# A change to a kernel

A Trainium2 kernel in raw Bass. Each change is traced through the code before it is run; then its result is given, and at the end why.

## The inputs

The reference program's inputs, by name, type and shape:

~~~text
x: float32 [128, 64, 256]
cond_1024: float32 [128, 256]
L0_cond_Wx: float32 [256, 256]
L0_cond_Wh: float32 [256, 256]
L0_cond_b: float32 [256]
L1_cond_weight: float32 [1, 256, 256, 1]
L2_cond_Wz: float32 [512, 256]
L2_cond_bz: float32 [256]
L2_cond_Wr: float32 [512, 256]
L2_cond_br: float32 [256]
L2_cond_Wh: float32 [512, 256]
L2_cond_bh: float32 [256]
L2_cond_Wp: float32 [256, 256]
L2_cond_bp: float32 [256]
L3_cond_w_W: float32 [512, 512]
L3_cond_w_b: float32 [512]
L3_cond_wx_W: float32 [256, 256]
L3_cond_wx_b: float32 [256]
L3_cond_wh_W: float32 [256, 256]
L3_cond_wh_b: float32 [256]
~~~

## The kernel

This version passes the check below. Parts that the changes do not touch are left out, as marked.

~~~python
import concourse.bass as bass
from concourse import mybir
from concourse.alu_op_type import AluOpType as ALU
from contextlib import ExitStack
F32 = mybir.dt.float32
F16 = mybir.dt.float16
I32 = mybir.dt.int32
ACT = mybir.ActivationFunctionType
AX = mybir.AxisListType.X
P = 128
D = 256
KC = D // P
UNROLL = 4
class Count:
    def __init__(self, eng, first):
        self.eng, self.first, self.known = eng, first, {}
    def __call__(self, k):
        if isinstance(self.first, int):
            return self.first + k
        if k not in self.known:
            self.known[k] = self.eng.snap(self.first + k)
        return self.known[k]
def build_kernel(nc, a, out):
    B, T, _ = a["x"].shape
    L = T * D // D
    assert B == P and T % UNROLL == 0 and a["x"].shape[2] == D
    GROUPS = T // UNROLL
    W_EXP, A_EXP = 14, 9
    CW = KC * D
    Z0, R0, C0, G0, P0, MX0, MH0, CHUNKS = 0, 2, 4, 6, 10, 11, 12, 14
    XMAX, HMAX = CHUNKS, CHUNKS + 1
    SZ, SR, SC, SG, SP, SM, SA = range(7)
    NS = 7
    ctx = ExitStack()
    with ctx:
        def sb(name, shape, dt=F32):
            return ctx.enter_context(nc.sbuf_tensor(name, shape, dt))
        def sem(name):
            return ctx.enter_context(nc.semaphore(name))
        X = sb("X", [P, T * D])
        X_il = X[:, :].rearrange("p (i l) -> p i l", l=L)
        stage = sb("stage", [P, 2, D])
# ... lines 43 to 48 stand in the diff
        wx0 = sb("wx0", [P, KC, D])
        wh0 = sb("wh0", [P, KC, D])
        b0 = sb("b0", [P, KC])
        h0T = sb("h0T", [P, 2, KC, B])
        w1 = sb("w1", [P, KC, D])
# ... lines 54 to 60 stand in the diff
        ey = sb("ey", [P, 2, D])
        eyT = sb("eyT", [P, 2, KC, B])
        mod = sb("mod", [P, 2, D])
        W = sb("W", [P, CHUNKS * CW])
        W_hi = sb("W_hi", [P, CHUNKS * CW], F16)
        W_lo = sb("W_lo", [P, CHUNKS * CW], F16)
        bz = sb("bz", [P, KC])
        br = sb("br", [P, KC])
        bc = sb("bc", [P, KC])
        bp = sb("bp", [P, KC])
        bg = sb("bg", [P, 2 * KC])
        bx = sb("bx", [P, KC])
        bm = sb("bm", [P, KC])
        bm_s = sb("bm_s", [P, KC])
        xmax = sb("xmax", [P, T])
        peak = sb("peak", [P, CHUNKS + 2])
        peak_all = sb("peak_all", [P, CHUNKS + 2])
        top = sb("top", [P, NS])
        power = sb("power", [P, NS])
        scale = sb("scale", [P, NS])
        undo = sb("undo", [P, NS])
        undo_sum = sb("undo_sum", [P, NS])
        scale_m = sb("scale_m", [P, 1])
        chunk_scale = sb("chunk_scale", [P, CHUNKS])
# ... lines 85 to 95 left out
        zc = sb("zc", [P, KC * B])
        h2 = sb("h2", [P, 2, KC * B])
        h2p = sb("h2p", [P, KC * B])
# ... lines 99 to 114 left out
        h3_lo = sb("h3_lo", [P, KC * B], F16)
        x4T = sb("x4T", [P, 2, KC * B])
        banks = [ctx.enter_context(nc.psum_tensor(f"bank{i}", [P, 512], F32)) for i in range(8)]
        pre = banks[0:2]
        tin = banks[2:4]
        tout = banks[4:6]
        setup_ps = banks[6:8]
        mod_ps = banks[4:6]
# ... lines 123 to 129 stand in the diff
        ident_ready = sem("ident_ready")
        pad_ready = sem("pad_ready")
        ones_ready = sem("ones_ready")
        staged = sem("staged")
        x_transposed = sem("x_transposed")
        xT_ready = sem("xT_ready")
        cond_transposed = sem("cond_transposed")
        condT_ready = sem("condT_ready")
        rnn_sum = sem("rnn_sum")
        rnn_h = [sem(f"rnn_h{k}") for k in range(KC)]
        h_transposed = sem("h_transposed")
        x1_ready = sem("x1_ready")
# ... lines 142 to 148 stand in the diff
        scales_ready = sem("scales_ready")
        w_scaled = sem("w_scaled")
        w_hi_ready = sem("w_hi_ready")
        w_lo_ready = sem("w_lo_ready")
        ey_ready = sem("ey_ready")
        e_transposed = sem("e_transposed")
        eyT_ready = sem("eyT_ready")
        mod_sum = sem("mod_sum")
# ... lines 157 to 190 left out
        mem_ready = sem("mem_ready")
        m_ready = sem("m_ready")
        oh_ready = sem("oh_ready")
        om_ready = sem("om_ready")
        h3_ready = sem("h3_ready")
        h3_hi_ready = sem("h3_hi_ready")
        h3_split = sem("h3_split")
        x4_ready = sem("x4_ready")
# ... lines 199 to 205 stand in the diff
        @block.sync
        def _(sp):
            GC = UNROLL * D
# ... lines 209 to 215 stand in the diff
            sp.dma_start(ov[:, 0:GC], X[:, 0:GC]).then_inc(stored, 16)
            with sp.Fori(1, GROUPS) as g:
                sp.wait_ge(x4_nat, g * UNROLL + UNROLL)
                sp.dma_start(ov[:, bass.ds(g * GC, GC)], X[:, bass.ds(g * GC, GC)]).then_inc(stored, 16)
            sp.wait_ge(stored, 16 * GROUPS)
        @block.gpsimd
        def _(pool):
            pool.memset(ident[:, :], 0.0).then_inc(ident_zero, 1)
            pool.memset(W[:, (CHUNKS - 1) * CW:], 0.0).then_inc(pad_ready, 1)
            pool.memset(ones[:, :], 1.0).then_inc(ones_ready, 1)
            pool.wait_ge(ident_zero, 1)
            pool.affine_select(out=ident[:, :], in_=ident[:, :], compare_op=ALU.not_equal, fill=1.0,
                               base=0, pattern=[[-1, P]], channel_multiplier=1).then_inc(ident_ready, 1)
            def rnn(t, j, n, pos):
                if valid(t, 3):
                    s = (j + 3) % 2
                    if t is None or t + 3 >= 2:
                        pool.wait_ge(x_transposed, n(2))
                    if (j + 3) % UNROLL == 0:
                        if t is None:
                            pool.wait_ge(x_loaded, (pos + 3) * (16 // UNROLL) + 16)
                        else:
                            pool.wait_ge(x_loaded, 16 * ((t + 3) // UNROLL + 1))
                    pool.tensor_tensor(stage[:, s, :], X[:, bass.ds((pos + 3) * D, D)], ones[:, :],
                                       ALU.mult).then_inc(staged, 1)
            pool.wait_ge(ones_ready, 1)
            for t in range(-3, UNROLL):
                rnn(t, t % UNROLL, lambda k, t=t: t + k, t)
            with pool.Fori(1, GROUPS - 1) as i:
# ... lines 245 to 255 stand in the diff
                        pool.wait_ge(e_transposed, n(1))
# ... lines 257 to 265 stand in the diff
                    modulate(None, j, lambda k, j=j: base(j + k), i * UNROLL + j)
            for t in range(T - UNROLL, T):
                modulate(t, t % UNROLL, lambda k, t=t: t + k, t)
            def bring(pos, ahead, slot, freed):
                if freed is not None:
                    pool.wait_ge(x2_transposed, freed)
                pool.tensor_tensor(stage[:, slot % 2, :], X[:, bass.ds((pos + ahead) * D, D)], ones[:, :],
                                   ALU.mult).then_inc(staged2, 1)
            def gates(t, j, n, pos):
                if valid(t):
                    h = h2p[:, :] if j == 0 and (t is None or t > 0) else h2[:, (j + 1) % 2, :]
                    pool.wait_ge(z_ready, n(1))
                    pool.tensor_tensor(zh[:, :], zT[:, :], h, ALU.mult).then_inc(zh_ready, 1)
                    pool.wait_ge(zh_ready, n(1))
                    pool.tensor_tensor(keep[:, :], h, zh[:, :], ALU.subtract).then_inc(keep_ready, 1)
                if valid(t, -2):
# ... lines 282 to 284 left out
                    pool.tensor_tensor(x4T[:, j % 2, :], x3T[:, (j + 2) % UNROLL, :], h3[:, j % 2, :],
                                       ALU.add).then_inc(x4_ready, 1)
                if valid(t):
                    pool.wait_ge(h2_ready, n(1))
                    pool.tensor_tensor(x3T[:, j, :], x2T[:, j % 2, :], h2[:, j % 2, :], ALU.add
                                       ).then_inc(x3_ready, 1)
                    pool.wait_ge(x3_hi_ready, n(1))
                    pool.tensor_tensor(x3_lo[:, :], x3T[:, j, :], x3_hi[:, :], ALU.subtract
                                       ).then_inc(x3_split, 1)
                if valid(t, -1):
                    pool.wait_ge(out_ready, n(0))
                    pool.tensor_tensor(oh[:, :], outT[:, :], h3[:, j % 2, :], ALU.mult)
                    pool.tensor_scalar(one_o[:, :], outT[:, :], -1.0, 1.0, ALU.mult, ALU.add
                                       ).then_inc(oh_ready, 1)
# ... lines 299 to 305 stand in the diff
                base = Count(pool, i * UNROLL)
                for j in range(UNROLL):
                    gates(None, j, lambda k, j=j: base(j + k), i * UNROLL + j)
            for t in range(T - UNROLL, T + 3):
# ... lines 310 to 347 stand in the diff
                    rnn(None, j, lambda k, j=j: base(j + k), i * UNROLL + j)
            for t in range(T - UNROLL, T):
                rnn(t, t % UNROLL, lambda k, t=t: t + k, t)
            def modulate(t, j, n, pos):
                if valid(t, 2):
                    act.wait_ge(e_transposed, n(3))
                    nc.scalar.activation(eyT[:, j % 2, :, :].rearrange("p c b -> p (c b)"),
                                         tin[j % 2][:, 0:KC * B], ACT.Copy).then_inc(eyT_ready, 1)
            for t in range(-2, UNROLL):
                modulate(t, t % UNROLL, lambda k, t=t: t + k, t)
            act.wait_ge(scales_ready, 1)
            act.wait_ge(weights_loaded, 16 * 14)
            with act.Fori(1, GROUPS - 1) as i:
                base = Count(act, i * UNROLL)
                done = act.snap(i)
                for j in range(UNROLL):
                    modulate(None, j, lambda k, j=j: base(j + k), i * UNROLL + j)
                    chunk = W[:, bass.ds(i * CW - CW, CW)]
                    if j == 0:
                        nc.scalar.activation(chunk, chunk, ACT.Copy,
                                             scale=chunk_scale[:, bass.ds(i - 1, 1)]).then_inc(w_scaled, 1)
                    if j == 2:
                        act.wait_ge(w_scaled, done)
                        nc.scalar.activation(W_hi[:, bass.ds(i * CW - CW, CW)], chunk, ACT.Copy
# ... lines 372 to 377 stand in the diff
                                                bias=b[:, f:f + 1], scale=undo_sum[:, column:column + 1])
                last.then_inc(ready, 1)
            def gates(t, j, n, pos):
                if valid(t):
                    act.wait_ge(r_sum, n(1))
                    gate(rT, R_ps, ACT.Sigmoid, SR, br, r_ready)
                if valid(t):
                    act.wait_ge(z_sum, n(1))
                    gate(zT, Z_ps, ACT.Sigmoid, SZ, bz, z_ready)
                if valid(t, 1):
# ... lines 388 to 390 left out
                    nc.scalar.activation(x2T[:, (j + 1) % 2, :], XIN_ps[:, 0:KC * B], ACT.Copy,
                                         scale=scale[:, SA:SA + 1]).then_inc(x2T_ready, 1)
                if valid(t, -3):
                    act.wait_ge(x4_transposed, n(-2))
                    nc.scalar.activation(X[:, bass.ds((pos - 3) * D, D)], XOUT_ps[:, 0:D], ACT.Copy,
                                         scale=undo[:, SA:SA + 1]).then_inc(x4_nat, 1)
                if valid(t):
                    act.wait_ge(c_sum, n(1))
                    gate(cT, C_ps, ACT.Tanh, SC, bc, c_ready)
                if valid(t, -1):
                    act.wait_ge(hid_sum, n(0))
                    gate(hidT, HID_ps, ACT.Sigmoid, SG, bg, hid_ready)
                    act.wait_ge(out_sum, n(0))
                    gate(outT, OUT_ps, ACT.Sigmoid, SG, bg[:, KC:], out_ready)
                if valid(t) and j == UNROLL - 1 and (t is None or t < T - 1):
                    act.wait_ge(p_sum, (pos + 1) // UNROLL if t is not None else group(pos))
                    gate(pT, P_ps, ACT.Tanh, SP, bp, p_ready)
                if valid(t, -1):
                    act.wait_ge(mem_ready, n(0))
                    gate(mT, mem, ACT.Tanh, SM, bx, m_ready)
# ... lines 411 to 413 left out
            with act.Fori(1, GROUPS - 1) as i:
                base = Count(act, i * UNROLL)
                nth = act.snap(i + 1)
                group = lambda pos: nth
                for j in range(UNROLL):
                    gates(None, j, lambda k, j=j: base(j + k), i * UNROLL + j)
            for t in range(T - UNROLL, T + 3):
# ... lines 421 to 434 stand in the diff
                    nc.vector.tensor_tensor(x1, tout[(j + 1) % 2][:, 0:D], x1, ALU.add).then_inc(x1_ready, 1)
                if valid(t, -2):
# ... lines 437 to 469 stand in the diff
                base = Count(dve, i * UNROLL)
                for j in range(UNROLL):
# ... lines 472 to 507 stand in the diff
                    if t is None or t >= 2:
                        dve.wait_ge(x2_nat, n(-1))
                    nc.vector.tensor_tensor(mod[:, j % 2, :], mod_ps[j % 2][:, 0:D], gain[:, :], ALU.mult
                                            ).then_inc(mod_ready, 1)
                if valid(t, -1):
                    dve.wait_ge(mod_ready, n(0))
                    x2 = X_il[:, :, bass.ds(pos - 1, 1)]
# ... lines 515 to 520 stand in the diff
                for j in range(UNROLL):
                    modulate(None, j, lambda k, j=j: base(j + k), i * UNROLL + j)
# ... lines 523 to 528 stand in the diff
            link(last)
            nc.vector.tensor_copy(h2_hi[:, :], h2[:, 1, :])
            nc.vector.tensor_copy(h3_hi[:, :], h3[:, 1, :]).then_inc(h3_hi_ready, 1)
# ... lines 532 to 541 stand in the diff
                    dve.wait_ge(r_ready, n(1))
                    nc.vector.tensor_tensor(rh[:, :], rT[:, :], h, ALU.mult).then_inc(rh_ready, 1)
                if valid(t, -2):
                    dve.wait_ge(m_ready, n(-1))
                    dve.wait_ge(oh_ready, n(-1))
                    nc.vector.scalar_tensor_tensor(om[:, :], mT[:, :], scale[:, SA:SA + 1], one_o[:, :],
                                                   ALU.mult, ALU.mult).then_inc(om_ready, 1)
                if valid(t):
                    dve.wait_ge(rh_ready, n(1))
                    nc.vector.tensor_copy(rh_hi[:, :], rh[:, :]).then_inc(rh_hi_ready, 1)
                if valid(t, -2):
                    dve.wait_ge(om_ready, n(-1))
                    nc.vector.tensor_tensor(h3[:, j % 2, :], om[:, :], oh[:, :], ALU.add).then_inc(h3_ready, 1)
# ... lines 555 to 574 left out
                if valid(t):
                    dve.wait_ge(c_ready, n(1))
                    nc.vector.scalar_tensor_tensor(zc[:, :], cT[:, :], scale[:, SA:SA + 1], zT[:, :],
                                                   ALU.mult, ALU.mult).then_inc(zc_ready, 1)
                    dve.wait_ge(keep_ready, n(1))
                    dve.wait_ge(zc_ready, n(1))
                    nc.vector.tensor_tensor(h2[:, j % 2, :], zc[:, :], keep[:, :], ALU.add).then_inc(h2_ready, 1)
                    if t is None or t < T - 1:
# ... lines 583 to 590 left out
                if valid(t, -1):
                    dve.wait_ge(mem_sum, n(0))
                    dve.wait_ge(hid_ready, n(0))
                    for f in range(KC):
                        at = slice(f * B, (f + 1) * B)
                        last = nc.vector.scalar_tensor_tensor(mem_h[:, at], M_ps[:, KC * B + f * B:KC * B + (f + 1) * B],
                                                              bm_s[:, f:f + 1], hidT[:, at], ALU.add, ALU.mult)
                    last.then_inc(mem_h_ready, 1)
                    dve.wait_ge(mem_h_ready, n(0))
                    nc.vector.tensor_tensor(mem[:, :], M_ps[:, 0:KC * B], mem_h[:, :], ALU.add
                                            ).then_inc(mem_ready, 1)
                if valid(t) and j == UNROLL - 1 and (t is None or t < T - 1):
                    dve.wait_ge(p_ready, nth(t, pos))
                    nc.vector.tensor_scalar(h2_hi[:, :], pT[:, :], scale[:, SA:SA + 1], None, ALU.mult
                                            ).then_inc(h2_hi_ready, 1)
                    nc.vector.tensor_scalar(h2p[:, :], pT[:, :], scale[:, SA:SA + 1], None, ALU.mult)
                    dve.wait_ge(h2_hi_ready, pairs(t, j, pos, 1))
                    nc.vector.scalar_tensor_tensor(h2_lo[:, :], pT[:, :], scale[:, SA:SA + 1], h2_hi[:, :],
                                                   ALU.mult, ALU.subtract).then_inc(h2_next, 1)
            known = {}
            def nth(t, pos):
                return (t + 1) // UNROLL if t is not None else known["nth"]
# ... lines 613 to 620 left out
            with dve.Fori(1, GROUPS - 1) as i:
# ... lines 622 to 624 left out
                known["nth"] = dve.snap(i + 1)
                for j in range(UNROLL):
                    gates(None, j, lambda k, j=j: base(j + k), i * UNROLL + j)
            for t in range(T - UNROLL, T + 3):
                gates(t, t % UNROLL, lambda k, t=t: t + k, t)
        @block.tensor
        def _(pe):
            def mm(dst, lhsT, rhs, start=False):
                return nc.tensor.matmul(dst, lhsT, rhs, start=start, stop=True, skip_group_check=True)
            def transposed(dst, src):
# ... lines 635 to 648 stand in the diff
                            h = h0T[:, (j + 1) % 2, k, :]
                        for f in range(KC):
# ... lines 651 to 656 stand in the diff
                            mm(pre[(j + 1) % 2][:, f * B:(f + 1) * B], wx0[:, k, f * P:(f + 1) * P],
                               xT[:, (j + 1) % 2, k, :], start=(k == 0 and f == 0))
                if valid(t, 2):
                    pe.wait_ge(staged, n(3))
# ... lines 661 to 666 stand in the diff
                            pe.wait_ge(rnn_h[k], T)
                    if t is None or t >= 3:
# ... lines 669 to 682 stand in the diff
            last.then_inc(norm_sum, 1)
            with pe.Fori(1, GROUPS - 1) as i:
                base = Count(pe, i * UNROLL)
                for j in range(UNROLL):
                    rnn(None, j, lambda k, j=j: base(j + k), i * UNROLL + j)
            for t in range(T - UNROLL, T + 1):
                rnn(t, t % UNROLL, lambda k, t=t: t + k, t)
            def modulate(t, j, n, pos):
                if valid(t):
                    pe.wait_ge(eyT_ready, n(1))
                    if t is None or t >= 2:
                        pe.wait_ge(mod_ready, n(-1))
                    for k in range(KC):
                        last = mm(mod_ps[j % 2][:, 0:D], eyT[:, j % 2, k, :], w1T[:, k, :], start=(k == 0))
                    last.then_inc(mod_sum, 1)
                if valid(t, 2):
                    pe.wait_ge(ey_ready, n(3))
                    if t is None or t >= 0:
                        pe.wait_ge(eyT_ready, n(1))
                    transposed(tin[j % 2], ey[:, j % 2, :]).then_inc(e_transposed, 1)
            for t in range(-2, UNROLL):
                modulate(t, t % UNROLL, lambda k, t=t: t + k, t)
            with pe.Fori(1, GROUPS - 1) as i:
                base = Count(pe, i * UNROLL)
                for j in range(UNROLL):
                    modulate(None, j, lambda k, j=j: base(j + k), i * UNROLL + j)
            for t in range(T - UNROLL, T):
                modulate(t, t % UNROLL, lambda k, t=t: t + k, t)
            def product(dst, w_at, x_hi, x_lo, begins=False):
                for k in range(KC):
                    for f in range(KC):
                        c, at = w_at(k, f), slice(k * B, (k + 1) * B)
                        for w, x in ((W_hi, x_hi), (W_hi, x_lo), (W_lo, x_hi)):
                            last = mm(dst[:, f * B:(f + 1) * B], w[:, c:c + P], x[:, at], begins)
                            begins = False
                return last
            def high_part(dst, w_at, x_hi):
                for k in range(KC):
                    for f in range(KC):
                        for w in (W_hi, W_lo):
                            mm(dst[:, f * B:(f + 1) * B], w[:, w_at(k, f):w_at(k, f) + P], x_hi[:, k * B:(k + 1) * B])
            def low_part(dst, w_at, x_lo):
                for k in range(KC):
                    for f in range(KC):
                        last = mm(dst[:, f * B:(f + 1) * B], W_hi[:, w_at(k, f):w_at(k, f) + P],
                                  x_lo[:, k * B:(k + 1) * B])
                return last
            def block_at(chunk):
                return lambda k, f: chunk * CW + k * D + f * P
            def fused_at(half, part):
                return lambda k, f: (G0 + 2 * half + k) * CW + part * D + f * P
            def memory_of_x(t, n):
# ... lines 735 to 737 left out
                product(M_ps, block_at(MX0), x3_hi, x3_lo, True)
            def gates(t, j, n, pos):
                if valid(t, -1) and j == 0:
                    memory_of_x(t, n)
                if valid(t):
                    pe.wait_ge(h2_next, n(1))
                    product(R_ps, block_at(R0 + 1), h2_hi, h2_lo).then_inc(r_sum, 1)
                    product(Z_ps, block_at(Z0 + 1), h2_hi, h2_lo).then_inc(z_sum, 1)
# ... lines 746 to 754 left out
                if valid(t, 2):
# ... lines 756 to 758 left out
                    if j == 0 and (t is None or t > 0):
                        pe.wait_ge(p_ready, nth(t, j))
                    transposed(XIN_ps, stage[:, j % 2, :]).then_inc(x2_transposed, 1)
                if valid(t):
                    pe.wait_ge(rh_hi_ready, n(1))
                    high_part(C_ps, block_at(C0 + 1), rh_hi)
                    pe.wait_ge(rh_split, n(1))
                    low_part(C_ps, block_at(C0 + 1), rh_lo).then_inc(c_sum, 1)
                if valid(t, -1):
# ... lines 768 to 771 left out
                    product(M_ps[:, KC * B:], block_at(MH0), h3_hi, h3_lo).then_inc(mem_sum, 1)
# ... lines 773 to 778 left out
                if valid(t, 1):
# ... lines 780 to 782 left out
                    product(Z_ps, block_at(Z0), x2_hi, x2_lo, True)
                if valid(t) and j == UNROLL - 1 and (t is None or t < T - 1):
                    pe.wait_ge(h2_split_p, nth(t, j))
                    product(P_ps, block_at(P0), h2_hi, h2_lo, True).then_inc(p_sum, 1)
                if valid(t, 1):
                    if t is None or t >= 0:
                        pe.wait_ge(c_ready, n(1))
                    product(C_ps, block_at(C0), x2_hi, x2_lo, True)
                    if t is None or t >= 0:
                        pe.wait_ge(r_ready, n(1))
                    product(R_ps, block_at(R0), x2_hi, x2_lo, True)
            known = {}
            def nth(t, j):
                return (t + 1) // UNROLL if t is not None else known["nth" if j else "before"]
            pe.wait_ge(w_lo_ready, CHUNKS)
# ... lines 798 to 800 left out
            with pe.Fori(1, GROUPS - 1) as i:
                base = Count(pe, i * UNROLL)
                known["nth"], known["before"] = pe.snap(i + 1), pe.snap(i)
                for j in range(UNROLL):
                    gates(None, j, lambda k, j=j: base(j + k), i * UNROLL + j)
            for t in range(T - UNROLL, T + 3):
                gates(t, t % UNROLL, lambda k, t=t: t + k, t)
_INS = ["x", "cond_1024", "L0_cond_Wx", "L0_cond_Wh", "L0_cond_b", "L1_cond_weight", "L2_cond_Wz", "L2_cond_bz",
        "L2_cond_Wr", "L2_cond_br", "L2_cond_Wh", "L2_cond_bh", "L2_cond_Wp", "L2_cond_bp", "L3_cond_w_W",
        "L3_cond_w_b", "L3_cond_wx_W", "L3_cond_wx_b", "L3_cond_wh_W", "L3_cond_wh_b"]
def kernel(**inputs):
# ... lines 812 to 816 left out
    for name in _INS:
        arr = np.ascontiguousarray(inputs[name])
        arrays[f"in_{name}"] = arr
        aps[name] = nc.dram_tensor(f"in_{name}", arr.shape, mybir.dt.from_np(arr.dtype), kind="ExternalInput").ap()
    out = nc.dram_tensor("out_x", arrays["in_x"].shape, F32, kind="ExternalOutput").ap()
# ... lines 822 to 824 left out
~~~

## The check

Each version is built for the chip and then run in the instruction-level simulator with its race detector on. The run must end, and the outputs must be finite and agree with the reference within bounds. A version can fail by a data race, a semaphore race, a deadlock, NaN or inf, wrong values, a read of memory that it has not written, or a refusal by the build. The simulator fills memory that was never written with NaN and refuses most reads of bytes that still belong to an earlier tile. The race detector takes semaphore waits and drains, with what follows from them, as order. Queue order serves between TensorE's matmuls and transposes, except in the row-tile case below; on another engine it does not order a compute instruction's write after an earlier compute instruction's read, whatever the distance. It also counts as data races, when nothing orders them, two engines on one PSUM bank and 32-partition quadrant, reads included; two matmuls from different row tiles of one tiling mode into one bank and quadrant; and two Pool instructions in which different Q7 cores both read or both write the same 16 partitions, the cores being counted from each operand's start partition. A wait on an engine's compute instruction covers its earlier compute instructions. Most reads of SBUF or PSUM bytes last written under another tensor's name are refused, padding included.

## Change 1, to the kernel above

~~~diff
--- before.py
+++ after.py
@@ -43,6 +43,7 @@
         xT = sb("xT", [P, 2, KC, B])
         ident = sb("ident", [P, P])
         ones = sb("ones", [P, D])
+        warm = sb("warm", [P, 1])
         cond = sb("cond", [P, D])
         condT = sb("condT", [P, KC, B])
         condT2 = sb("condT2", [P, KC, B])
@@ -54,7 +55,6 @@
         w1T = sb("w1T", [P, KC, D])
         w1T2 = sb("w1T2", [P, KC, D])
         norm_v = sb("norm_v", [P, D])
-        norm_s = sb("norm_s", [P, D])
         norm_r = sb("norm_r", [P, D])
         norm_q = sb("norm_q", [P, D])
         gain = sb("gain", [P, D])
@@ -123,7 +123,10 @@
         R_ps, Z_ps, C_ps, HID_ps, OUT_ps, M_ps, XIN_ps, XOUT_ps = banks
         P_ps = XIN_ps[:, KC * B:]
         x_loaded = sem("x_loaded")
-        small_loaded = sem("small_loaded")
+        wx_loaded = sem("wx_loaded")
+        cond_loaded = sem("cond_loaded")
+        wh_loaded = sem("wh_loaded")
+        b0_loaded = sem("b0_loaded")
         w1_loaded = sem("w1_loaded")
         weights_loaded = sem("weights_loaded")
         ident_zero = sem("ident_zero")
@@ -142,7 +145,6 @@
         w1_transposed = sem("w1_transposed")
         w1T_ready = sem("w1T_ready")
         norm_sum = sem("norm_sum")
-        norm_root = sem("norm_root")
         setup_step = sem("setup_step")
         peaks_ready = sem("peaks_ready")
         peaks_shared = sem("peaks_shared")
@@ -199,7 +201,6 @@
         x4_transposed = sem("x4_transposed")
         x4_nat = sem("x4_nat")
         stored = sem("stored")
-        state_ready = sem("state_ready")
         def valid(t, off=0):
             return t is None or 0 <= t + off < T
         block = ctx.enter_context(nc.Block())
@@ -209,7 +210,19 @@
             xv = a["x"].rearrange("b t d -> b (t d)")
             ov = out.rearrange("b t d -> b (t d)")
             sp.dma_start(X[:, 0:GC], xv[:, 0:GC]).then_inc(x_loaded, 16)
-            with sp.Fori(1, GROUPS) as g:
+            sp.wait_ge(x_loaded, 16)
+            sp.dma_start(X[:, GC:2 * GC], xv[:, GC:2 * GC]).then_inc(x_loaded, 16)
+            for first, name, n in ((Z0, "L2_cond_Wz", 2), (R0, "L2_cond_Wr", 2), (C0, "L2_cond_Wh", 2),
+                                   (G0, "L3_cond_w_W", 4), (P0, "L2_cond_Wp", 1), (MX0, "L3_cond_wx_W", 1),
+                                   (MH0, "L3_cond_wh_W", 1)):
+                src = a[name].rearrange("(c p) n -> p c n", p=P)
+                sp.dma_start(W[:, first * CW:(first + n) * CW].rearrange("p (c n) -> p c n", n=src.shape[2]),
+                             src).then_inc(weights_loaded, 16)
+            for dst, name in ((bz, "L2_cond_bz"), (br, "L2_cond_br"), (bc, "L2_cond_bh"), (bp, "L2_cond_bp"),
+                              (bg, "L3_cond_w_b"), (bx, "L3_cond_wx_b"), (bm, "L3_cond_wh_b")):
+                sp.dma_start(dst[:, :], a[name].rearrange("(c p) -> p c", p=P),
+                             allow_slow_non_contiguous=True).then_inc(weights_loaded, 16)
+            with sp.Fori(2, GROUPS) as g:
                 sp.wait_ge(x_loaded, g * 16)
                 sp.dma_start(X[:, bass.ds(g * GC, GC)], xv[:, bass.ds(g * GC, GC)]).then_inc(x_loaded, 16)
             sp.wait_ge(x4_nat, UNROLL)
@@ -245,11 +258,12 @@
                 base = Count(pool, i * UNROLL)
                 for j in range(UNROLL):
                     rnn(None, j, lambda k, j=j: base(j + k), i * UNROLL + j)
-            for t in range(T - UNROLL, T):
-                rnn(t, t % UNROLL, lambda k, t=t: t + k, t)
-            pool.wait_ge(peaks_ready, 1)
-            pool.partition_all_reduce(peak_all[:, :], peak[:, :], P, bass.bass_isa.ReduceOp.max
-                                      ).then_inc(peaks_shared, 1)
+            def share_peaks(nth, first, end):
+                pool.wait_ge(peaks_ready, nth)
+                pool.partition_all_reduce(peak_all[:, first:end], peak[:, first:end], P,
+                                          bass.bass_isa.ReduceOp.max).then_inc(peaks_shared, 1)
+            rnn(T - UNROLL, 0, lambda k: T - UNROLL + k, T - UNROLL)
+            share_peaks(1, 0, CHUNKS)
             def modulate(t, j, n, pos):
                 if valid(t, 2):
                     if t is None or t >= 0:
@@ -257,9 +271,10 @@
                     pool.tensor_tensor(ey[:, j % 2, :], X_il[:, :, bass.ds(pos + 2, 1)], cond[:, :],
                                        ALU.mult).then_inc(ey_ready, 1)
             pool.wait_ge(x1_ready, T)
-            pool.wait_ge(small_loaded, 64)
+            pool.wait_ge(cond_loaded, 16)
             for t in range(-2, UNROLL):
                 modulate(t, t % UNROLL, lambda k, t=t: t + k, t)
+            share_peaks(2, CHUNKS, CHUNKS + 2)
             with pool.Fori(1, GROUPS - 1) as i:
                 base = Count(pool, i * UNROLL)
                 for j in range(UNROLL):
@@ -299,7 +314,6 @@
                 if valid(t, 3):
                     bring(pos, 3, j + 1, None if t is not None and t < -1 else n(2))
             pool.wait_ge(x2_nat, L)
-            pool.wait_ge(state_ready, 1)
             for t in range(-3, UNROLL):
                 gates(t, t % UNROLL, lambda k, t=t: t + k, t)
             with pool.Fori(1, GROUPS - 1) as i:
@@ -310,38 +324,24 @@
                 gates(t, t % UNROLL, lambda k, t=t: t + k, t)
         @block.scalar
         def _(act):
-            def cols(v, width):
-                return v.rearrange("(c p) n -> p c n", p=P), width
-            def bias(dst, src):
-                act.dma_start(dst[:, :], src.rearrange("(c p) -> p c", p=P),
-                              allow_slow_non_contiguous=True).then_inc(weights_loaded, 16)
-            act.dma_start(wx0[:, :, :], a["L0_cond_Wx"].rearrange("(c p) n -> p c n", p=P)).then_inc(small_loaded, 16)
-            act.dma_start(cond[:, :], a["cond_1024"]).then_inc(small_loaded, 16)
-            act.dma_start(wh0[:, :, :], a["L0_cond_Wh"].rearrange("(c p) n -> p c n", p=P)).then_inc(small_loaded, 16)
+            act.dma_start(wx0[:, :, :], a["L0_cond_Wx"].rearrange("(c p) n -> p c n", p=P)).then_inc(wx_loaded, 16)
+            act.dma_start(cond[:, :], a["cond_1024"]).then_inc(cond_loaded, 16)
+            act.dma_start(wh0[:, :, :], a["L0_cond_Wh"].rearrange("(c p) n -> p c n", p=P)).then_inc(wh_loaded, 16)
             act.dma_start(b0[:, :], a["L0_cond_b"].rearrange("(c p) -> p c", p=P),
-                          allow_slow_non_contiguous=True).then_inc(small_loaded, 16)
+                          allow_slow_non_contiguous=True).then_inc(b0_loaded, 16)
             act.dma_start(w1[:, :, :], a["L1_cond_weight"].rearrange("e (c p) i f -> p c (e i f)", p=P)
                           ).then_inc(w1_loaded, 16)
-            for first, name, n in ((Z0, "L2_cond_Wz", 2), (R0, "L2_cond_Wr", 2), (C0, "L2_cond_Wh", 2),
-                                   (G0, "L3_cond_w_W", 4), (P0, "L2_cond_Wp", 1), (MX0, "L3_cond_wx_W", 1),
-                                   (MH0, "L3_cond_wh_W", 1)):
-                src = a[name].rearrange("(c p) n -> p c n", p=P)
-                act.dma_start(W[:, first * CW:(first + n) * CW].rearrange("p (c n) -> p c n", n=src.shape[2]),
-                              src).then_inc(weights_loaded, 16)
-            for dst, name in ((bz, "L2_cond_bz"), (br, "L2_cond_br"), (bc, "L2_cond_bh"), (bp, "L2_cond_bp"),
-                              (bg, "L3_cond_w_b"), (bx, "L3_cond_wx_b"), (bm, "L3_cond_wh_b")):
-                bias(dst, a[name])
+            act.wait_ge(ones_ready, 1)
+            nc.scalar.activation(warm[:, :], ones[:, 0:1], ACT.Sigmoid)
             def rnn(t, j, n, pos):
                 if valid(t):
                     act.wait_ge(rnn_sum, n(1))
                     for f in range(KC):
                         nc.scalar.activation(h0T[:, j % 2, f, :], pre[j % 2][:, f * B:(f + 1) * B], ACT.Tanh,
                                              bias=b0[:, f:f + 1]).then_inc(rnn_h[f], 1)
-            act.wait_ge(small_loaded, 64)
+            act.wait_ge(b0_loaded, 16)
             for t in range(UNROLL):
                 rnn(t, t % UNROLL, lambda k, t=t: t + k, t)
-            act.wait_ge(setup_step, 1)
-            nc.scalar.activation(norm_s[:, :], norm_v[:, :], ACT.Sqrt).then_inc(norm_root, 1)
             with act.Fori(1, GROUPS - 1) as i:
                 base = Count(act, i * UNROLL)
                 for j in range(UNROLL):
@@ -372,6 +372,7 @@
                                              ).then_inc(w_hi_ready, 1)
             for t in range(T - UNROLL, T):
                 modulate(t, t % UNROLL, lambda k, t=t: t + k, t)
+            act.wait_ge(scales_ready, 2)
             def gate(dst, src, func, column, b, ready):
                 for f in range(KC):
                     last = nc.scalar.activation(dst[:, f * B:(f + 1) * B], src[:, f * B:(f + 1) * B], func,
@@ -421,14 +422,15 @@
                 gates(t, t % UNROLL, lambda k, t=t: t + k, t)
         @block.vector
         def _(dve):
-            dve.wait_ge(cond_transposed, 1)
-            nc.vector.tensor_copy(condT[:, :, :].rearrange("p c b -> p (c b)"), setup_ps[0][:, 0:KC * B]
-                                  ).then_inc(condT_ready, 1)
             def rnn(t, j, n, pos):
                 if valid(t, 2):
                     dve.wait_ge(x_transposed, n(3))
                     nc.vector.tensor_copy(xT[:, j % 2, :, :].rearrange("p c b -> p (c b)"),
                                           tin[j % 2][:, 0:KC * B]).then_inc(xT_ready, 1)
+                if t == -2:
+                    dve.wait_ge(cond_transposed, 1)
+                    nc.vector.tensor_copy(condT[:, :, :].rearrange("p c b -> p (c b)"), setup_ps[0][:, 0:KC * B]
+                                          ).then_inc(condT_ready, 1)
                 if valid(t, -1):
                     dve.wait_ge(h_transposed, n(0))
                     x1 = X[:, bass.ds((pos - 1) * D, D)]
@@ -437,33 +439,65 @@
                     dve.wait_ge(x1_ready, n(-1))
                     nc.vector.tensor_reduce(xmax[:, bass.ds(pos - 2, 1)], X[:, bass.ds((pos - 2) * D, D)],
                                             AX, ALU.max, apply_absolute_value=True)
-            for t in range(-2, UNROLL):
-                rnn(t, t % UNROLL, lambda k, t=t: t + k, t)
             chain = [0]
             def link(ins):
                 chain[0] += 1
                 ins.then_inc(setup_step, 1)
                 dve.wait_ge(setup_step, chain[0])
-            dve.wait_ge(w1_transposed, 1)
-            nc.vector.tensor_copy(w1T[:, :, :].rearrange("p c o -> p (c o)"), setup_ps[1][:, 0:CW]
-                                  ).then_inc(w1T_ready, 1)
-            dve.wait_ge(w1T_ready, 1)
-            nc.vector.tensor_tensor(w1T2[:, :, :].rearrange("p c o -> p (c o)"),
-                                    w1T[:, :, :].rearrange("p c o -> p (c o)"),
-                                    w1T[:, :, :].rearrange("p c o -> p (c o)"), ALU.mult)
-            nc.vector.tensor_tensor(condT2[:, :, :].rearrange("p c b -> p (c b)"),
-                                    condT[:, :, :].rearrange("p c b -> p (c b)"),
-                                    condT[:, :, :].rearrange("p c b -> p (c b)"), ALU.mult
-                                    ).then_inc(w1T_ready, 1)
-            dve.wait_ge(norm_sum, 1)
-            link(nc.vector.tensor_scalar(norm_v[:, :], setup_ps[0][:, 0:D], 1.0 / D, 1e-8, ALU.mult, ALU.add))
-            dve.wait_ge(norm_root, 1)
-            link(nc.vector.reciprocal(norm_r[:, :], norm_s[:, :]))
-            link(nc.vector.tensor_tensor(norm_q[:, :], norm_r[:, :], norm_r[:, :], ALU.mult))
-            link(nc.vector.tensor_tensor(norm_q[:, :], norm_q[:, :], norm_v[:, :], ALU.mult))
-            link(nc.vector.tensor_scalar(norm_q[:, :], norm_q[:, :], -0.5, 1.5, ALU.mult, ALU.add))
-            link(nc.vector.tensor_tensor(gain[:, :], norm_r[:, :], norm_q[:, :], ALU.mult))
-            link(nc.vector.tensor_scalar(gain[:, :], gain[:, :], float(D) ** -0.5, None, ALU.mult))
+            def flat(tile):
+                return tile[:, :, :].rearrange("p c n -> p (c n)")
+            def squares():
+                dve.wait_ge(w1_transposed, 1)
+                nc.vector.tensor_copy(flat(w1T), setup_ps[1][:, 0:CW]).then_inc(w1T_ready, 1)
+                nc.vector.tensor_tensor(flat(condT2), flat(condT), flat(condT), ALU.mult)
+                dve.wait_ge(w1T_ready, 1)
+                nc.vector.tensor_tensor(flat(w1T2), flat(w1T), flat(w1T), ALU.mult).then_inc(w1T_ready, 1)
+            def first_guess():
+                dve.wait_ge(norm_sum, 1)
+                link(nc.vector.tensor_scalar(norm_v[:, :], setup_ps[0][:, 0:D], 1.0 / D, 1e-8, ALU.mult, ALU.add))
+                link(nc.vector.tensor_scalar(norm_r[:, :].bitcast(I32), norm_v[:, :].bitcast(I32), -0.5,
+                                             float(0x5F3759DF), ALU.mult, ALU.add))
+            def refine():
+                link(nc.vector.tensor_tensor(norm_q[:, :], norm_r[:, :], norm_r[:, :], ALU.mult))
+                link(nc.vector.scalar_tensor_tensor(norm_q[:, :], norm_q[:, :], -0.5, norm_v[:, :],
+                                                    ALU.mult, ALU.mult))
+                link(nc.vector.scalar_tensor_tensor(norm_r[:, :], norm_q[:, :], 1.5, norm_r[:, :],
+                                                    ALU.add, ALU.mult))
+            def widest(column, first, count):
+                return nc.vector.tensor_reduce(top[:, column:column + 1], peak_all[:, first:first + count], AX,
+                                               ALU.max)
+            def power_of_two(first, end, least, e):
+                at = slice(first, end)
+                link(nc.vector.tensor_scalar(top[:, at], top[:, at], least, None, ALU.max))
+                link(nc.vector.tensor_scalar(power[:, at].bitcast(I32), top[:, at].bitcast(I32), 0x7F800000, None,
+                                             ALU.bitwise_and))
+                nc.vector.tensor_scalar(scale[:, at].bitcast(I32), power[:, at].bitcast(I32), -1.0,
+                                        float((254 + e) << 23), ALU.mult, ALU.add)
+                link(nc.vector.tensor_scalar(undo[:, at], power[:, at], 2.0 ** -e, None, ALU.mult))
+            def weight_scales():
+                dve.wait_ge(peaks_shared, 1)
+                for column, first, count in ((SZ, Z0, 2), (SR, R0, 2), (SC, C0, 2), (SG, G0, 4), (SP, P0, 1)):
+                    widest(column, first, count)
+                link(widest(SM, MX0, 2))
+                power_of_two(0, SA, 2.0 ** -100, W_EXP)
+                for c0, count, column in ((Z0, 2, SZ), (R0, 2, SR), (C0, 2, SC), (G0, 4, SG), (P0, 1, SP),
+                                          (MX0, 3, SM)):
+                    last = nc.vector.tensor_copy(chunk_scale[:, c0:c0 + count],
+                                                 scale[:, column:column + 1].to_broadcast([P, count]))
+                last.then_inc(scales_ready, 1)
+            def activation_scale():
+                dve.wait_ge(peaks_shared, 2)
+                link(widest(SA, XMAX, 2))
+                power_of_two(SA, NS, 1.0, A_EXP)
+                nc.vector.tensor_scalar(undo_sum[:, :], undo[:, :], undo[:, SA:SA + 1], None, ALU.mult)
+                link(nc.vector.tensor_scalar(scale_m[:, :], scale[:, SM:SM + 1], scale[:, SA:SA + 1], None,
+                                             ALU.mult))
+                nc.vector.tensor_scalar(bm_s[:, :], bm[:, :], scale_m[:, :], None, ALU.mult).then_inc(scales_ready, 1)
+            for t in range(-2, UNROLL):
+                rnn(t, t % UNROLL, lambda k, t=t: t + k, t)
+                if t == 1:
+                    squares()
+            first_guess()
             dve.wait_ge(weights_loaded, 16 * 14)
             dve.wait_ge(pad_ready, 1)
             with dve.Fori(1, GROUPS - 1) as i:
@@ -472,36 +506,16 @@
                     rnn(None, j, lambda k, j=j: base(j + k), i * UNROLL + j)
                 nc.vector.tensor_reduce(peak[:, bass.ds(i - 1, 1)], W[:, bass.ds(i * CW - CW, CW)], AX, ALU.max,
                                         apply_absolute_value=True)
+            nc.vector.tensor_reduce(peak[:, HMAX:HMAX + 1], cond[:, :], AX, ALU.max, apply_absolute_value=True
+                                    ).then_inc(peaks_ready, 1)
             for t in range(T - UNROLL, T + 2):
                 rnn(t, t % UNROLL, lambda k, t=t: t + k, t)
-            link(nc.vector.tensor_reduce(peak[:, HMAX:HMAX + 1], cond[:, :], AX, ALU.max,
-                                         apply_absolute_value=True))
+                if t == T - 3:
+                    weight_scales()
+                elif t < T:
+                    refine()
             nc.vector.tensor_reduce(peak[:, XMAX:XMAX + 1], xmax[:, :], AX, ALU.max).then_inc(peaks_ready, 1)
-            dve.wait_ge(peaks_shared, 1)
-            pk = peak_all
-            def widest(column, first, count):
-                return nc.vector.tensor_reduce(top[:, column:column + 1], pk[:, first:first + count], AX, ALU.max)
-            widest(SZ, Z0, 2)
-            widest(SR, R0, 2)
-            widest(SC, C0, 2)
-            widest(SG, G0, 4)
-            widest(SP, P0, 1)
-            widest(SM, MX0, 2)
-            link(widest(SA, XMAX, 2))
-            nc.vector.tensor_scalar(top[:, 0:SA], top[:, 0:SA], 2.0 ** -100, None, ALU.max)
-            link(nc.vector.tensor_scalar(top[:, SA:NS], top[:, SA:NS], 1.0, None, ALU.max))
-            link(nc.vector.tensor_scalar(power[:, :].bitcast(I32), top[:, :].bitcast(I32), 0x7F800000, None,
-                                         ALU.bitwise_and))
-            for lo_, hi_, e in ((0, SA, W_EXP), (SA, NS, A_EXP)):
-                nc.vector.tensor_scalar(scale[:, lo_:hi_].bitcast(I32), power[:, lo_:hi_].bitcast(I32), -1.0,
-                                        float((254 + e) << 23), ALU.mult, ALU.add)
-                last = nc.vector.tensor_scalar(undo[:, lo_:hi_], power[:, lo_:hi_], 2.0 ** -e, None, ALU.mult)
-            link(last)
-            for c0, n, s in ((Z0, 2, SZ), (R0, 2, SR), (C0, 2, SC), (G0, 4, SG), (P0, 1, SP), (MX0, 3, SM)):
-                nc.vector.tensor_copy(chunk_scale[:, c0:c0 + n], scale[:, s:s + 1].to_broadcast([P, n]))
-            nc.vector.tensor_scalar(undo_sum[:, :], undo[:, :], undo[:, SA:SA + 1], None, ALU.mult)
-            link(nc.vector.tensor_scalar(scale_m[:, :], scale[:, SM:SM + 1], scale[:, SA:SA + 1], None, ALU.mult))
-            nc.vector.tensor_scalar(bm_s[:, :], bm[:, :], scale_m[:, :], None, ALU.mult).then_inc(scales_ready, 1)
+            link(nc.vector.tensor_scalar(gain[:, :], norm_r[:, :], float(D) ** -0.5, None, ALU.mult))
             def modulate(t, j, n, pos):
                 if valid(t):
                     dve.wait_ge(mod_sum, n(1))
@@ -515,6 +529,7 @@
                     nc.vector.tensor_tensor(x2, mod[:, (j + 1) % 2, :], x2, ALU.add).then_inc(x2_nat, 1)
             for t in range(UNROLL):
                 modulate(t, t % UNROLL, lambda k, t=t: t + k, t)
+            activation_scale()
             with dve.Fori(1, GROUPS - 1) as i:
                 base = Count(dve, i * UNROLL)
                 chunks = dve.snap(i)
@@ -523,6 +538,8 @@
                 dve.wait_ge(w_hi_ready, chunks)
                 nc.vector.tensor_tensor(W_lo[:, bass.ds(i * CW - CW, CW)], W[:, bass.ds(i * CW - CW, CW)],
                                         W_hi[:, bass.ds(i * CW - CW, CW)], ALU.subtract).then_inc(w_lo_ready, 1)
+            for t in range(T - UNROLL, T + 1):
+                modulate(t, t % UNROLL, lambda k, t=t: t + k, t)
             for dst in (h2, h3):
                 last = nc.vector.tensor_scalar(dst[:, 1, :], condT[:, :, :].rearrange("p c b -> p (c b)"),
                                                scale[:, SA:SA + 1], None, ALU.mult)
@@ -532,10 +549,6 @@
             dve.wait_ge(h3_hi_ready, 1)
             nc.vector.tensor_tensor(h2_lo[:, :], h2[:, 1, :], h2_hi[:, :], ALU.subtract).then_inc(h2_next, 1)
             nc.vector.tensor_tensor(h3_lo[:, :], h3[:, 1, :], h3_hi[:, :], ALU.subtract).then_inc(h3_split, 1)
-            link(nc.vector.memset(h2p[:, :], 0.0))
-            nc.vector.memset(zc[:, :], 0.0).then_inc(state_ready, 1)
-            for t in range(T - UNROLL, T + 1):
-                modulate(t, t % UNROLL, lambda k, t=t: t + k, t)
             def gates(t, j, n, pos):
                 if valid(t):
                     h = h2p[:, :] if j == 0 and (t is None or t > 0) else h2[:, (j + 1) % 2, :]
@@ -635,14 +648,15 @@
                 for c in range(KC):
                     last = nc.tensor.transpose(dst[:, c * P:(c + 1) * P], src[:, c * P:(c + 1) * P], ident[:, :])
                 return last
-            pe.wait_ge(ident_ready, 1)
-            pe.wait_ge(small_loaded, 64)
-            transposed(setup_ps[0], cond).then_inc(cond_transposed, 1)
+            def keep_warm(count):
+                for _ in range(count):
+                    nc.tensor.transpose(setup_ps[0][:, 0:P], ident[:, :], ident[:, :])
             def rnn(t, j, n, pos):
                 if valid(t):
                     for k in range(KC):
                         if t == 0:
                             pe.wait_ge(condT_ready, 1)
+                            pe.wait_ge(wh_loaded, 16)
                             h = condT[:, k, :]
                         else:
                             pe.wait_ge(rnn_h[k], n(0))
@@ -651,6 +665,8 @@
                             last = mm(pre[j % 2][:, f * B:(f + 1) * B], wh0[:, k, f * P:(f + 1) * P], h)
                     last.then_inc(rnn_sum, 1)
                 if valid(t, 1):
+                    if t == -1:
+                        pe.wait_ge(wx_loaded, 16)
                     pe.wait_ge(xT_ready, n(2))
                     for k in range(KC):
                         for f in range(KC):
@@ -661,6 +677,9 @@
                     if t is None or t >= 0:
                         pe.wait_ge(xT_ready, n(1))
                     transposed(tin[j % 2], stage[:, j % 2, :]).then_inc(x_transposed, 1)
+                if t == -2:
+                    pe.wait_ge(cond_loaded, 16)
+                    transposed(setup_ps[0], cond).then_inc(cond_transposed, 1)
                 if valid(t, -1):
                     if t == T:
                         for k in range(KC):
@@ -669,14 +688,17 @@
                         pe.wait_ge(x1_ready, n(-2))
                     transposed(tout[(j + 1) % 2], h0T[:, (j + 1) % 2, :, :].rearrange("p c b -> p (c b)")
                                ).then_inc(h_transposed, 1)
+            pe.wait_ge(ident_ready, 1)
+            keep_warm(12)
             for t in range(-2, UNROLL):
                 rnn(t, t % UNROLL, lambda k, t=t: t + k, t)
-            pe.wait_ge(w1_loaded, 16)
-            for c in range(KC):
-                for o in range(KC):
-                    last = nc.tensor.transpose(setup_ps[1][:, c * D + o * P:c * D + (o + 1) * P],
-                                               w1[:, o, c * P:(c + 1) * P], ident[:, :])
-            last.then_inc(w1_transposed, 1)
+                if t == 1:
+                    pe.wait_ge(w1_loaded, 16)
+                    for c in range(KC):
+                        for o in range(KC):
+                            last = nc.tensor.transpose(setup_ps[1][:, c * D + o * P:c * D + (o + 1) * P],
+                                                       w1[:, o, c * P:(c + 1) * P], ident[:, :])
+                    last.then_inc(w1_transposed, 1)
             pe.wait_ge(w1T_ready, 2)
             for k in range(KC):
                 last = mm(setup_ps[0][:, 0:D], condT2[:, k, :], w1T2[:, k, :], start=(k == 0))
~~~

### Trace

1. Hunks in diff order.
 - 43: adds `warm` [P,1].
 - 54: drops `norm_s`.
 - 123: `small_loaded` becomes `wx_loaded`, `cond_loaded`, `wh_loaded`, `b0_loaded`.
 - 142: drops `norm_root`.
 - 199: drops `state_ready`.
 - 209: SP loads X group 1, then the 14 weight and bias DMAs; its loop starts at 2.
 - 245: Pool keeps one tail `rnn` and gets `share_peaks(1, 0, CHUNKS)`.
 - 257: Pool waits `cond_loaded`; adds `share_peaks(2, CHUNKS, CHUNKS + 2)`.
 - 299: drops the `state_ready` wait.
 - 310: ACT loses the weight DMAs and Sqrt, gains the `warm` sigmoid and `b0_loaded`.
 - 372: ACT waits `scales_ready` 2.
 - 421: DVE's `condT` copy moves to t=-2.
 - 437: DVE setup becomes functions (`squares`, `first_guess`, `refine`, `weight_scales`, `activation_scale`).
 - 472: the HMAX reduce moves before the tail; its `link` goes; the XMAX reduce follows the tail.
 - 515, 523: `activation_scale` and the tail `modulate` move.
 - 532: memsets of `h2p`, `zc` go.
 - 635 to 669: PE gains `keep_warm`, split waits, moved transposes of `cond` and `w1`.

2. Sizes. PE waits `w_lo_ready` for CHUNKS = 14, and the loop `Fori(1, GROUPS - 1)` supplies it once per trip, so GROUPS = 16 and T = 64. SP: load 0 gives 16, the wait takes 16, load 1 gives 32; the loop at g=2 waits 32, at g=15 waits 240. Each increment is separated from the next by a wait. Seven weight DMAs plus seven biases make 14, matching `16 * 14`.

3. Do the split load semaphores cover each reader? PE reads `wx0` after `wx_loaded` at t=-1, `wh0` after `wh_loaded` at t=0, `cond` after `cond_loaded` at t=-2. ACT reads `b0` after `b0_loaded`. DVE reads `cond` in the HMAX reduce; it waited `cond_transposed` 1 at t=-2, which PE raised after `cond_loaded`. All are covered.

4. Startup order. PE at t=-2 waits `staged` 1, transposes into `tin[0]`, then `cond` into bank 6. DVE at t=-2 waits `x_transposed` 1, then `cond_transposed` 1. PE at t=0 waits `condT_ready`. No circular wait appears. The 12 `keep_warm` transposes write bank 6 before the `cond` transposes on the same PE queue; DVE reads the bank only after `cond_transposed`. Their source, `ident`, is covered by `ident_ready`.

5. `squares()` reads `condT` on DVE without a direct wait. The copy raised `condT_ready`, PE waited for it before the t=0 matmuls, and PE raises `w1_transposed` after those. DVE waits `w1_transposed`, so the write is ordered first. `w1T` is read after `w1T_ready` 1. The `condT2` write precedes the second increment on DVE, so PE's wait for 2 covers both squares. The norm matmul then overwrites bank 6 after DVE's old read.

6. Does the new root converge? The guess uses int32 views with fp32 arithmetic; rounding to 24 bits barely moves the seed. `refine` computes q = r², q = -0.5·q·v, r = (q + 1.5)·r, the Newton step. The tail calls it at t = 60, 62 and 63 (t = 61 does `weight_scales`), three times: relative error about 3e-2, 2e-3, 5e-6, then fp32 level. Every instruction goes through `link`, so each read follows its write.

7. Pool tail: `rnn(60)` stages position 63; `valid(61, 3)` is false, so dropping the rest loses nothing. `peaks_ready` 1 comes from the HMAX reduce after DVE's loop, which needs only Pool's loop. `peak[:, 0:14]` is complete then, because the increment covers the earlier DVE reduces. DVE takes `peaks_shared` 1 at t=61. Pool then waits `x1_ready` 64, which DVE reaches at t=64. The second share waits `peaks_ready` 2, and DVE takes its result after `modulate(3)`, whose inputs do not need it. No deadlock.

8. Removed memsets: was `h2p` or `zc` read early? At t=0, h is `h2[:, 1, :]`; `h2p` is first read at t=4, after the j=3 write. `zc` is read after `zc_ready`. Pool's first `h2` read waits `z_ready` 1, which follows `z_sum`, itself behind PE's `h2_next` wait, after DVE's initialisation. Closed by that chain.

9. The removed `link`. The old order was `rnn(T + 1)`, then `link(nc.vector.tensor_reduce(peak[:, HMAX:HMAX + 1], ...))`, then the XMAX reduce. That link waited on a DVE instruction later than every `xmax` writer. The new order is the loop to t=65, then directly `nc.vector.tensor_reduce(peak[:, XMAX:XMAX + 1], xmax[:, :], AX, ALU.max)`.
 At t=64 DVE issues the x1 add (`x1_ready` 64), then waits `x1_ready` 63 and writes `xmax[:, 62]`. At t=65 `valid(65, -1)` is false; `valid(65, -2)` waits `n(-1)` = 64 and writes `xmax[:, 63]`. Neither `refine` nor `weight_scales` runs, since t < T fails. The XMAX reduce is next, reading all 64 columns.

10. Does any wait order those writes? `x1_ready` 64 covers only instructions up to the x1 add at t=64; both reduces come later and carry no increment. The last `link` before is inside `refine` at t=63. The wait inside the following `link(... gain ...)` comes after the read. The Trainium skill's VectorE page says the per-operation DRAIN does not make a same-engine read-after-write safe and that stale tails were measured. Here a [P,1] result is consumed by the very next instruction, so columns 62 and 63 are read unordered.

11. Remaining places. In `weight_scales`, `link(widest(SM, ...))` covers the other columns, and the linked `undo` write covers `scale`. In `activation_scale`, `undo_sum` and `bm_s` read after links. `gain` is linked before `modulate`. ACT waits `scales_ready` 2 before using `undo_sum`. The `warm` output has no reader, and its input is covered by `ones_ready`.

12. Weighing. One fault stands, present on every schedule: the last two `xmax` writes and the XMAX reduce, all on DVE, with nothing between that orders them. Values may well come out right in the simulator, but its race detector takes only waits and drains as order on DVE, so a data race on `xmax` is the expected first failure.

Verdict before the run: it fails with a data race (chance of passing: 4 in 100).

### Result

The version failed with a data race.

~~~text
RaceCondition: Single-core race (core 0)
READ(xmax) without proper synchronization with prior op WRITE(xmax) which is DVE instruction #237, but this READ is only synchronized with DVE instructions through #236.
Prior Instruction I-1163 : DVE TensorReduce wait:S[x1_ready]>=63 out=[dt.float32@xmax_set+62:[[64, 128], [1, 1]]] in=[dt.float32@X_set+15872:[[16384, 128], [1, 256]]] op=AluOpType.max axis=AxisListType.X apply_absolute_value=True 
Current Instruction I-1166 : DVE TensorReduce out=[dt.float32@peak_set+14:[[16, 128], [1, 1]]] in=[dt.float32@xmax_set:[[64, 128], [1, 64]]] op=AluOpType.max axis=AxisListType.X  update:S[peaks_ready]++1
~~~

## Trying a fix

Steps 9 and 10 found this fault. Instruction #237 is I-1163, the t = 65 write of `xmax+62`+1; I-1166, the XMAX reduce, reads all 64 columns with order only through #236. A wait on a later DVE instruction would repair it; the `gain` link supplies it if issued first.

~~~diff
--- before.py
+++ after.py
@@ -515,6 +515,6 @@
                 elif t < T:
                     refine()
+            link(nc.vector.tensor_scalar(gain[:, :], norm_r[:, :], float(D) ** -0.5, None, ALU.mult))
             nc.vector.tensor_reduce(peak[:, XMAX:XMAX + 1], xmax[:, :], AX, ALU.max).then_inc(peaks_ready, 1)
-            link(nc.vector.tensor_scalar(gain[:, :], norm_r[:, :], float(D) ** -0.5, None, ALU.mult))
             def modulate(t, j, n, pos):
                 if valid(t):
~~~

The wait inside `link` counts the `gain` write, which follows every `xmax` write, so both last columns are covered before the XMAX reduce. The swap adds no semaphore, count or buffer; `gain` stays linked before `modulate`, and `peaks_ready` still reaches 2. The waits on `peaks_shared` and `scales_ready` form no cycle. What remains is a second fault that the first one hid, perhaps around left-out lines or the values of the new root; a pass is likely. Chance of passing: 89 in 100.

The patched version passed the check.

The run confirms that the swap cures the fault in the simulator; the patched version was not run on a chip. The swap gives up issuing the XMAX reduce, and so the second `peaks_ready`, ahead of `gain`. The try calls I-1163 "the t = 65 write": its wait `x1_ready` 63 and column 62 belong to t = 64, and t = 65 writes column 63.

## Why change 1 failed

The check takes only semaphore waits and drains, with what follows from them, as order on DVE. The skill's VectorE page says that the flush after each DVE operation does not make a same-engine read-after-write safe. Before the change, the linked HMAX reduce stood after the tail loop, and its wait covered the earlier `xmax` writes.

On a chip, column 63 is written directly before the read and may be read stale. Column 62 has one DVE operation between, which removed staleness in the page's measurement. Chip behaviour here is not run.

The trace in hindsight. The verdict before the run was right, and steps 9 and 10 decided it.
Step 10 says "a [P,1] result is consumed by the very next instruction, so columns 62 and 63". This is true of column 63 only; between the column 62 write and the read stands the column 63 reduce. Both remain unordered for the checker.
The value T = 64 is confirmed by the 64-column `xmax` read. The patched version leaves the startup order, the removed memsets, the Newton root and the split load semaphores as they were, which settles the doubts of steps 3 to 8 in the simulator.

To carry over. When a change moves or unlinks a DVE instruction whose completion wait stood between earlier DVE writes and a later DVE read, check which wait still covers the last of those writes, those of a loop's final trips included.
